# A change to a kernel

A Trainium2 kernel in raw Bass. Each change is traced through the code before it is run; then its result is given, and at the end why.

## The inputs

The reference program's inputs, by name, type and shape:

~~~text
x: float32 [4, 1024, 256]
ctx_1024: float32 [4, 77, 256]
fside_BxS_0: float32 [4, 1024]
mask_BxS2_bk0: bool [4, 77]
L0_xattn_ln_gamma: float32 [256]
L0_xattn_null_kv: float32 [2, 64]
L0_xattn_Wq: float32 [256, 512]
L0_xattn_Wkv: float32 [256, 1024]
L0_xattn_Wo: float32 [512, 256]
L0_xattn_out_gamma: float32 [256]
L0_xattn_w_gate: float32 [256, 8]
L0_xattn_w1: float32 [8, 256, 1024]
L0_xattn_w2: float32 [8, 1024, 256]
L0_ffn_gate_w: float32 [8, 256]
L0_ffn_W1: float32 [8, 256, 1024]
L0_ffn_b1: float32 [8, 1024]
L0_ffn_W2: float32 [8, 1024, 256]
L0_ffn_b2: float32 [8, 256]
L0_ffn_sW1: float32 [256, 1024]
L0_ffn_sb1: float32 [1024]
L0_ffn_sW2: float32 [1024, 256]
L0_ffn_sb2: float32 [256]
~~~

## The kernel

This version passes the check below. Parts that the changes do not touch are left out, as marked.

~~~python
from contextlib import ExitStack
import concourse.bass as bass
from concourse import mybir
F32 = mybir.dt.float32
I32 = mybir.dt.int32
U8 = mybir.dt.uint8
ALU = mybir.AluOpType
ACT = mybir.ActivationFunctionType
AX = mybir.AxisListType
ds = bass.ds
P = 128
B, N, D = 4, 1024, 256
KC = D // P
NCTX = 77
NK = NCTX + 1
H, DH = 8, 64
NQ = H * DH // P
SK = H * NK
PK = 640
PC = PK // P
E = 8
# ... lines 22 to 25 left out
T = B * N
NT = T // P
NP_ = NT // 2
TPB = N // P
R = 2 * P
RW = 272
# ... lines 32 to 35 left out
G2 = (2 * T + E * (R - 1)) // R
S2 = G2 * R
SPARE = 2 * P
S1ROWS = S1 + 2 * T
EPS = 1e-5
FMAX = 3.4028234663852886e38
RSQRT_SEED = 1597463007.0
def build(nc, io):
    with ExitStack() as ctx:
        def sb(name, shape, dt=F32):
            return ctx.enter_context(nc.sbuf_tensor(name, shape, dt))
        def sem(name):
            return ctx.enter_context(nc.semaphore(name))
        bank = [ctx.enter_context(nc.psum_tensor(f"bank{i}", [P, 512], F32)) for i in range(8)]
        xs1 = nc.dram_tensor("xs1", [S1ROWS, RW], F32).ap()
        xs2 = nc.dram_tensor("xs2", [S2, RW], F32).ap()
        xn2 = nc.dram_tensor("xn2", [T, D], F32).ap()
        acc1 = nc.dram_tensor("acc1", [T + SPARE, D], F32).ap()
        out = io["out"]
        X = sb("X", [P, NT, D])
        AR = sb("AR", [P, NT, RW])
        ident = sb("ident", [P, P])
# ... lines 58 to 62 left out
        iota_256k = sb("iota_256k", [P, NT // 2])
        iota_t = sb("iota_t", [P, G2])
        iota_e = sb("iota_e", [P, E])
# ... lines 66 to 69 left out
        ogam = sb("ogam", [P, D])
# ... lines 71 to 76 left out
        wg2 = sb("wg2", [P, KC, E])
# ... lines 78 to 84 left out
        VW = area2[:, :].rearrange("p (b c d) -> p b c d", b=B, c=PC)
# ... lines 86 to 91 left out
        ctxT = area3[:, 4096:4712].rearrange("p (k n) -> p k n", k=KC)
        score = [[area3[:, PK * (2 * i + u):PK * (2 * i + u + 1)] for u in range(2)] for i in range(2)]
        pT = [area3[:, PK * (4 + u):PK * (5 + u)].rearrange("p (c n) -> p c n", c=PC) for u in range(2)]
        b1b = [sb(f"b1b{i}", [P, FC]) for i in range(2)]
# ... lines 96 to 117 stand in the diff
        SCN = sb("SCN", [P, 2, E, NT])
        POS = sb("POS", [P, 2, NT, E])
# ... lines 120 to 145 stand in the diff
             "probT_ps", "probT_ready"))
        dve_self = sem("dve_self")
        rt_sub, rt_exp, rt_hot, rt_pos, rt_done = (sem(n) for n in ("rt_sub", "rt_exp", "rt_hot", "rt_pos", "rt_done"))
        rows_out, rows_out2 = sem("rows_out"), sem("rows_out2")
        x_rows = [sem(f"x_rows{i}") for i in range(2)]
        meta_in = [sem(f"meta_in{i}") for i in range(2)]
        w1_in = [sem(f"w1_in{i}") for i in range(2)]
        w2_in = [sem(f"w2_in{i}") for i in range(2)]
        shared_out = [sem(f"shared_out{i}") for i in range(2)]
        xT_ps, xT_ready, h_ps, h_ready, y_ps, y_ready, added1, added2 = (sem(n) for n in (
# ... lines 156 to 163 stand in the diff
        block = ctx.enter_context(nc.Block())
        def rows(dram, g, width=D):
            return dram[ds(g * R, R), 0:width].rearrange("(h p) d -> p h d", p=P)
        def run_steps(eng, step, lo, first, last, hi, chain=None, per=0):
            for s in range(lo, first):
                step(s, s % 2)
            with eng.Fori(first // 2, last // 2) as i:
                if chain:
                    chain.enter((i - first // 2) * per)
                step(2 * i, 0)
                step(2 * i + 1, 1)
                if chain:
                    chain.leave((last - first) // 2, per)
            for s in range(last, hi):
                step(s, s % 2)
        def wait_apart(eng, cell, own, n):
            eng.wait_ge(own, n)
            eng.tensor_tensor(cell[:, 1:2], cell[:, 0:1], cell[:, 0:1], ALU.add)
        class Chain:
            def __init__(self, eng, own):
                self.eng, self.own, self.n, self.base = eng, own, 0, 0
            def link(self, ins, scratch=None):
                ins.then_inc(self.own, 1)
                self.n += 1
                if scratch:
                    wait_apart(self.eng, scratch, self.own, self.base + self.n)
                else:
                    self.eng.wait_ge(self.own, self.base + self.n)
# ... lines 192 to 196 left out
        def known(s, least):
            return not isinstance(s, int) or s >= least
        def below(s, end):
            return not isinstance(s, int) or s < end
        @block.sync
        def _(sp):
            def par(dst, src):
                sp.dma_start(dst, src).then_inc(par_in, 16)
# ... lines 205 to 212 left out
            for b in range(B):
                sp.dma_start(X[:, b * TPB:(b + 1) * TPB, :],
                             io["x"][b * N:(b + 1) * N, :].rearrange("(t p) d -> p t d", p=P)).then_inc(x_in, 16)
            par(ogam[:], io["out_g"].partition_broadcast(P))
            par(sb2[:], io["sb2"].partition_broadcast(P))
            par(prob[:], io["probs"])
# ... lines 219 to 228 stand in the diff
                sp.dma_start(w2b[wb], io[name][ds(e, 1), :, :].rearrange("o p (c d) -> p (o c) d", c=FC)).then_inc(w2_in[wb], 16)
            sp.wait_ge(att_ps, NP_)
# ... lines 231 to 233 left out
            sp.wait_ge(rows_out, 16 * 2 * NT)
            def x_load(g, par, src):
                if known(g, 2):
                    sp.wait_ge(xT_ps, g - 1)
                sp.dma_start(xr[par][:], src).then_inc(x_rows[par], 16)
            for g in range(8):
                x_load(g, g % 2, rows(xs1, g))
            with sp.Fori(1, E // 2) as i:
                for h in range(2):
# ... lines 243 to 246 left out
                    for k in range(4):
                        x_load(8 * i + 4 * h + k, k % 2, rows(xs1, 8 * i + 4 * h + k))
            sp.wait_ge(h_ps, 4 * (G1 - 4))
            w1_load(0, "sW1", 0)
            sp.wait_ge(y_ps, G1 - 4)
# ... lines 252 to 267 stand in the diff
                sp.wait_ge(y_ready, G1 + t + 1)
                sp.dma_start(rows(out, t), y[par][:]).then_inc(shared_out[par], 16)
            def shared_step(t, par):
                x_load(G1 + t + 2, par, rows(xn2, t + 2))
                shared_store(t, par)
            run_steps(sp, shared_step, 0, 0, GS - 2, GS - 2)
            sp.wait_ge(rt_done, 2)
            sp.wait_ge(rows_out2, 16 * 2 * NT)
            def routed_w(t, wb):
# ... lines 277 to 281 left out
                sp.dma_start(b1b[wb][:], io["b1"][ds(e, 1), :, :].rearrange("o p c -> p (o c)")).then_inc(w1_in[wb], 16)
# ... lines 283 to 285 left out
                sp.dma_start(b2b[wb][:], io["b2"][ds(e, 1), :].broadcast_to([P, D])).then_inc(w2_in[wb], 16)
# ... lines 287 to 293 left out
            last = G2 - 2 - G2 % 2
            run_steps(sp, routed_step, 0, 2, last, G2 - 2)
            routed_w(G2 - 1, (G2 - 2) % 2)
            sp.wait_ge(added2, 32 * G2)
# ... lines 298 to 304 stand in the diff
            pe.wait_ge(par_in, 16 * NPAR)
            for kv in range(2):
                for q in range(NQ):
                    for k in range(KC):
# ... lines 309 to 313 left out
            for b in range(B):
                for k in range(KC):
                    n = b * KC + k
                    if n >= 2:
                        pe.wait_ge(m_ev, n - 1)
# ... lines 319 to 334 left out
            pe.wait_ge(m_ev, B * KC)
            pe.wait_ge(vw_ev, B * 3)
            pe.wait_ge(consts, NCONST)
            def transposes(dst, src, done):
                for u in range(2):
                    for k in range(KC):
                        last = nc.tensor.transpose(dst[:, (u * KC + k) * P:(u * KC + k + 1) * P],
# ... lines 342 to 348 stand in the diff
                    if known(s, 1) or u:
                        pe.wait_ge(score_ready, 2 * s + u)
                    for half in range(2):
                        for k in range(KC):
                            last = mm(bank[1 + half][:, 0:SK // 2], tT[:, u, k, :],
                                      MQ[:, ds(s // 4, 1), k, half * SK // 2:(half + 1) * SK // 2].rearrange("p b c -> p (b c)"),
# ... lines 355 to 400 stand in the diff
                mm(banks[1], ones[:], OH[:, 0:w, :, :].rearrange("p k j e -> p (k j e)"), start=True,
                   stop=True).then_inc(rt_pos, 1)
# ... lines 403 to 447 left out
            with pe.Fori(1, E // 2 - 1) as i:
                moe1_pair(i)
# ... lines 450 to 466 stand in the diff
                first_product(g, par, 0, 16 * 5 if isinstance(t, int) and t == 0 else None)
                if known(t, 1):
# ... lines 469 to 488 left out
        def _(act):
            A_ = nc.scalar.activation
            act.wait_ge(consts, NCONST)
            for dram, n in ((xs1, G1), (xs2, G2)):
                for h in range(2):
                    act.dma_start(dram[0:n * R, :].rearrange("(n h p) c -> h p n c", h=2, p=P)[h],
                                  fill[:, h, :].unsqueeze(1).broadcast_to([P, n, RW])).then_inc(filled, 16)
            act.dma_start(acc1[T:T + SPARE, :].rearrange("(h p) d -> p h d", p=P), fill[:, :, 0:D]).then_inc(filled, 16)
            act.dma_start(out[T:T + SPARE, :].rearrange("(h p) d -> p h d", p=P), fill[:, :, 0:D]).then_inc(filled, 16)
# ... lines 498 to 507 left out
            for n in range(B * 3):
                b, c = n // 3, 2 * (n % 3)
                w = min(2, PC - c)
# ... lines 511 to 541 stand in the diff
            route_exp(1)
            def x_turn(g, par):
# ... lines 544 to 546 left out
                A_(xT[par].rearrange("p k r -> p (k r)"), bank[0][:], ACT.Copy).then_inc(xT_ready, 1)
# ... lines 548 to 564 left out
            run_steps(act, moe1_step, 0, 2, G1 - 2, G1)
            def x2_tanh(s, par):
# ... lines 567 to 578 stand in the diff
                hidden(G1 + t, par, sb1)
            x_turn(G1, 0)
            run_steps(act, shared_step, 0, 2, GS, GS)
# ... lines 582 to 588 left out
        def _(v):
            ve = nc.vector
            chain = Chain(v, dve_self)
# ... lines 592 to 608 stand in the diff
            v.wait_ge(kv_ps, 1)
            for q in range(NQ):
                k = bank[q][:, 0:B * NCTX].rearrange("p (b n) -> p b n", b=B)
                ve.tensor_copy(KB[0:DH, :, q, 1:NK], k[0:DH])
                ve.tensor_copy(KB[DH:P, :, q, NK + 1:2 * NK], k[DH:P])
# ... lines 614 to 620 stand in the diff
                    last = ve.tensor_scalar(MQ[:, b, k, half * SK // 2:(half + 1) * SK // 2],
# ... lines 622 to 635 stand in the diff
                        v.wait_ge(probT_ps, 2 * (s - 2) + u + 1)
                    sc = score[par][u]
                    for half in range(2):
# ... lines 639 to 707 stand in the diff
                return a.unsqueeze(1).broadcast_to([P, NT, E])
# ... lines 709 to 715 left out
            def softmax(n):
                link(ve.tensor_reduce(mx, LG[:], AX.X, ALU.max))
                ve.tensor_tensor(RA[:], LG[:], bc(mx), ALU.subtract).then_inc(rt_sub, 1)
# ... lines 719 to 735 left out
            v.wait_ge(gate_ready, NP_)
# ... lines 737 to 774 left out
            ve.tensor_copy(t1, t0).then_inc(rt_done, 1)
# ... lines 776 to 782 left out
            def moe1_out(g, k, e):
# ... lines 784 to 787 left out
                scale_out(g, par, free, 16 * (g // 2 + 1), lambda u: meta[par][:, u, ds(e, 1)])
            for g in range(8):
                moe1_out(g, g, g // 4)
# ... lines 791 to 823 stand in the diff
            link(ve.scalar_tensor_tensor(RA[:], hot1, -2.0, RA[:], ALU.mult, ALU.add))
# ... lines 825 to 828 left out
            ve.tensor_tensor(OH[:, 0], OH[:, 0], OH[:, 1], ALU.add).then_inc(rt_hot, 1)
            both, hot1 = OH[:, 0], POS[:, 1]
            def shared_out_step(t, par):
                v.wait_ge(y_ps, G1 + t + 1)
                v.wait_ge(c_bias, t + 1)
                if known(t, 2):
                    v.wait_ge(shared_out[par], 16 * (t // 2))
                ve.tensor_tensor(y[par][:], bank[5 + par][:].rearrange("p (u d) -> p u d", u=2), X[:, ds(2 * t, 2), :],
                                 ALU.add).then_inc(y_ready, 1)
# ... lines 838 to 843 left out
            link(ve.tensor_tensor_scan(SCN[:, 0].rearrange("p e j -> p (e j)"), TO[:, 1].rearrange("p e j -> p (e j)"),
                                       tot.rearrange("p e j -> p (e j)"), 0.0, ALU.mult, ALU.add))
            count, tiles, end, start, off = (e8[:, i, :] for i in range(5))
# ... lines 847 to 855 stand in the diff
            link(ve.tensor_tensor(POS[:, 0], POS[:, 0], te(off), ALU.add))
            pick(p1, hot1, POS[:, 0])
            pick(p2, hot2, POS[:, 0])
            link(ve.tensor_copy(slot[0][:], p1))
# ... lines 860 to 869 stand in the diff
                g = M2 + t
                v.wait_ge(meta_in[par], 16 * (G1 // 2 + t // 2 + 1))
                link(ve.tensor_tensor(wsel[:], meta[par][:, :, 0:E], OHT[:, ds(t, 1), :].broadcast_to([P, 2, E]), ALU.mult))
# ... lines 873 to 886 left out
        def _(pool):
            po = nc.gpsimd
            tiles_done = pool.alloc_register("tiles_done")
            po.memset(area[:, 0:2496], 0.0).then_inc(kb_zero, 1)
            po.memset(area[:, 2496:6592], 0.0).then_inc(kb_zero, 1)
# ... lines 892 to 897 left out
            def iota(dst, pattern, base=0, mult=0, wait=False):
                const(po.iota(dst, pattern, base=base, channel_multiplier=mult, allow_small_or_imprecise_dtypes=True), wait)
# ... lines 900 to 915 left out
            po.memset(AR[:, :, CID:RW], 0.0).then_inc(kb_zero, 1)
            po.memset(seg1[:], 1.0).then_inc(kb_zero, 1)
            pool.wait_ge(kb_zero, 4)
# ... lines 919 to 943 stand in the diff
                        po.indirect_dma_start(dram, bass.IndirectOffsetOnAxis(ap=slot[k][:, j:j + 1], axis=0),
                                              AR[:, j, :], None).then_inc(done, 16)
            def scatter_add(dram, par, done):
# ... lines 947 to 958 stand in the diff
            def tile_step(n, dram, sums, first, done):
                def step(t, par):
                    if known(t, 2):
                        pool.wait_ge(done, 32 * (t - 1))
                    if below(t, n):
# ... lines 964 to 982 stand in the diff
            for i in range(2):
                pool.wait_ge(shared_out[i], 16 * GS // 2)
            run_steps(pool, tile_step(G2, xs2, out, M2, added2), 0, 2, G2 - G2 % 2, G2 + 1)
# ... lines 986 to 1028 left out
~~~

## The check

Each version is built for the chip and then run in the instruction-level simulator with its race detector on. The run must end, and the outputs must be finite and agree with the reference within bounds. A version can fail by a data race, a semaphore race, a deadlock, NaN or inf, wrong values, a read of memory that it has not written, or a refusal by the build. The simulator fills memory that was never written with NaN and refuses most reads of bytes that still belong to an earlier tile.

## Change 1, to the kernel above

~~~diff
--- before.py
+++ after.py
@@ -96,22 +96,23 @@
         b2b = [sb(f"b2b{i}", [P, D]) for i in range(2)]
         text = [sb(f"text{i}", [P, 2, D]) for i in range(2)]
         tT = sb("tT", [P, 2, KC, P])
-        z = sb("z", [P, 2, D])
+        z = [sb(f"z{i}", [P, 2, D]) for i in range(2)]
         act_a = [sb(f"act_a{i}", [P, 2, D]) for i in range(2)]
         aT = sb("aT", [P, 2, KC, P])
-        smax = [sb(f"smax{u}", [P, H]) for u in range(2)]
+        xnT = [aT, tT]
+        smax = [[sb(f"smax{i}{u}", [P, H]) for u in range(2)] for i in range(2)]
         ssum = [sb(f"ssum{u}", [P, H]) for u in range(2)]
         srec = [sb(f"srec{u}", [P, H]) for u in range(2)]
-        st6 = sb("st6", [P, 4, 6])
-        mv_in = sb("mv_in", [P, 2, 2])
+        st6 = sb("st6", [P, 2, 6])
         mv_out = sb("mv_out", [P, 2, 2])
-        var = sb("var", [P, 6])
-        rstd = sb("rstd", [P, 6])
-        nwt = sb("nwt", [P, 6])
-        rsc = sb("rsc", [P, 2])
+        var = sb("var", [P, 2])
+        rstd = sb("rstd", [P, 2])
+        nwt = sb("nwt", [P, 2])
+        ln = sb("ln", [P, 7, NT])
         LG = sb("LG", [P, NT, E])
         RA = sb("RA", [P, NT, E])
         RB = sb("RB", [P, NT, E])
+        rows6 = RB[:, :, 0:6]
         RT = sb("RT", [P, NT, E])
         OH = sb("OH", [P, 2, NT, E])
         TO = sb("TO", [P, 2, E, NT])
@@ -120,26 +121,28 @@
         v32 = sb("v32", [P, 16, NT])
         m1c = sb("m1c", [P, B, E])
         slot = [sb(f"slot{k}", [P, NT], I32) for k in range(2)]
-        cmp = sb("cmp", [P, E, NT // 2])
+        cmp = TO[:].rearrange("p k e j -> p (k e j)")[:, 0:E * NT // 2].rearrange("p (e n) -> p e n", e=E)
         e8 = sb("e8", [P, 5, E])
         OHT = sb("OHT", [P, G2, E])
-        oht2 = sb("oht2", [P, G2, E])
+        oht2 = SCN[:].rearrange("p k e j -> p (k e j)")[:, 0:G2 * E].rearrange("p (t e) -> p t e", e=E)
         eidf = sb("eidf", [P, G2])
         eid = sb("eid", [P, G2], I32)
         cell_v = sb("cell_v", [P, 2])
-        xr = [sb(f"xr{i}", [P, 2, D]) for i in range(2)]
+        xr = text
         meta = [sb(f"meta{i}", [P, 2, E + 1]) for i in range(2)]
         y = [sb(f"y{i}", [P, 2, D]) for i in range(2)]
-        yb = sb("yb", [P, 2, D])
+        yb = z[0]
         wsel = sb("wsel", [P, 2, E])
         wv = sb("wv", [P, 2])
         x_in, par_in, filled, consts, kb_zero = sem("x_in"), sem("par_in"), sem("filled"), sem("consts"), sem("kb_zero")
         kv_ps, k_ev, v_ev, m_ps, m_ev, vw_ps, vw_ev, maskb_ready = (sem(n) for n in (
             "kv_ps", "k_ev", "v_ev", "m_ps", "m_ev", "vw_ps", "vw_ev", "maskb_ready"))
-        (text_ready, textT_ps, textT_ready, att_ps, z_ready, rstd_ready, tanh_ready, a_ready, text_kept, a_kept,
-         aT_ps, aT_ready, gate_ps, gate_ready, acc_init) = (sem(n) for n in (
+        (text_ready, textT_ps, textT_ready, att_ps, z_ready, rstd_ready, tanh_ready, a_ready,
+         aT_ps, aT_ready, gate_ps, gate_ready) = (sem(n) for n in (
              "text_ready", "textT_ps", "textT_ready", "att_ps", "z_ready", "rstd_ready", "tanh_ready", "a_ready",
-             "text_kept", "a_kept", "aT_ps", "aT_ready", "gate_ps", "gate_ready", "acc_init"))
+             "aT_ps", "aT_ready", "gate_ps", "gate_ready"))
+        text_kept = [sem(f"text_kept{i}") for i in range(2)]
+        a_kept = [sem(f"a_kept{i}") for i in range(2)]
         (score_ps, score_ready, max_ready, sub_ready, exp_ready, rec_ready, prob_ready, probT_ps,
          probT_ready) = (sem(n) for n in (
              "score_ps", "score_ready", "max_ready", "sub_ready", "exp_ready", "rec_ready", "prob_ready",
@@ -156,8 +159,8 @@
             "xT_ps", "xT_ready", "h_ps", "h_ready", "y_ps", "y_ready", "added1", "added2"))
         acc_in = [sem(f"acc_in{i}") for i in range(2)]
         xn_out = [sem(f"xn_out{i}") for i in range(2)]
-        c_tanh, c_norm, c_kept, c_bias, c_x, cT_ps, cT_ready, cg_ps, cg_ready = (sem(n) for n in (
-            "c_tanh", "c_norm", "c_kept", "c_bias", "c_x", "cT_ps", "cT_ready", "cg_ps", "cg_ready"))
+        c_tanh, c_norm, c_stat, c_bias, c_x, cT_ps, cT_ready, cg_ps, cg_ready = (sem(n) for n in (
+            "c_tanh", "c_norm", "c_stat", "c_bias", "c_x", "cT_ps", "cT_ready", "cg_ps", "cg_ready"))
         NPAR = 14
         NCONST = 12
         M2 = G1 + GS
@@ -219,10 +222,15 @@
             par(wg1[:], io["wg1"].rearrange("(k p) n -> p k n", p=P))
             par(wg2[:], io["wg2"].rearrange("(k p) n -> p k n", p=P))
             par(sb1[:], io["sb1"])
-            def init_step(s, _):
-                sp.wait_ge(a_kept, s + 1)
-                sp.dma_start(rows(acc1, s), AR[:, ds(2 * s, 2), 0:D]).then_inc(acc_init, 16)
-            run_steps(sp, init_step, 0, 0, NP_, NP_)
+            def copy_step(s, par):
+                if below(s, NP_):
+                    sp.wait_ge(text_ready, s + 1)
+                    sp.dma_start(AR[:, ds(2 * s, 2), 0:D], text[par][:]).then_inc(text_kept[par], 16)
+                if known(s, 3):
+                    sp.wait_ge(a_ready, s - 2)
+                    sp.dma_start(AR[:, ds(2 * s - 6, 2), 0:D], act_a[1 - par][:]).then_inc(a_kept[1 - par], 16)
+                    sp.dma_start(rows(acc1, s - 3), act_a[1 - par][:]).then_inc(a_kept[1 - par], 16)
+            run_steps(sp, copy_step, 0, 4, NP_, NP_ + 3)
             def w1_load(e, name, wb):
                 sp.dma_start(w1b[wb], io[name][ds(e, 1), :, :].rearrange("o p (k f) -> p (o k) f", k=KC)).then_inc(w1_in[wb], 16)
             def w2_load(e, name, wb):
@@ -252,16 +260,18 @@
             w2_load(0, "sW2", 0)
             sp.wait_ge(added1, 32 * G1)
             def acc_step(s, par):
-                if below(s, NP_):
-                    if known(s, 2):
-                        sp.wait_ge(c_x, s - 1)
-                    sp.dma_start(y[par][:], rows(acc1, s)).then_inc(acc_in[par], 16)
-                if known(s, 1):
-                    sp.wait_ge(c_norm, s)
-                    sp.dma_start(rows(xn2, s - 1), text[1 - par][:]).then_inc(xn_out[1 - par], 16)
-            run_steps(sp, acc_step, 0, 2, NP_, NP_ + 1)
+                if known(s, 2):
+                    sp.wait_ge(c_x, s - 1)
+                sp.dma_start(y[par][:], rows(acc1, s)).then_inc(acc_in[par], 16)
+            run_steps(sp, acc_step, 0, 2, NP_, NP_)
+            def xn_step(s, par):
+                sp.wait_ge(c_norm, s + 1)
+                sp.dma_start(rows(xn2, s), text[par][:]).then_inc(xn_out[par], 16)
+                sp.dma_start(AR[:, ds(2 * s, 2), 0:D], text[par][:]).then_inc(xn_out[par], 16)
+            run_steps(sp, xn_step, 0, 0, NP_, NP_)
             for i in range(2):
-                sp.wait_ge(xn_out[i], 16 * NP_ // 2)
+                sp.wait_ge(xn_out[i], 32 * NP_ // 2)
+            sp.wait_ge(cT_ps, NP_)
             for t in range(2):
                 x_load(G1 + t, t, rows(xn2, t))
             def shared_store(t, par):
@@ -298,7 +308,6 @@
             for i in range(2):
                 sp.wait_ge(shared_out[i], 16 * GS // 2)
             sp.wait_ge(filled, 16 * 6)
-            sp.wait_ge(acc_init, 16 * NP_)
         @block.tensor
         def _(pe):
             mm = nc.tensor.matmul
@@ -342,7 +351,7 @@
                                                    src[:, u, k * P:(k + 1) * P], ident[:])
                 last.then_inc(done, 1)
             def att_step(s, par):
-                A, Bs, C = below(s, NP_), known(s, 1) and below(s, NP_ + 1), known(s, 2)
+                A, Bs, C = known(s, 0) and below(s, NP_), known(s, 2) and below(s, NP_ + 2), known(s, 3)
                 def scores(u):
                     if u == 0:
                         pe.wait_ge(textT_ready, s + 1)
@@ -355,46 +364,48 @@
                                       start=(k == 0), stop=(k == KC - 1))
                     last.then_inc(score_ps, 1)
                 def prob_t(u):
-                    pe.wait_ge(prob_ready, 2 * (s - 1) + u + 1)
+                    pe.wait_ge(prob_ready, 2 * (s - 2) + u + 1)
                     for c in range(PC):
                         last = nc.tensor.transpose(bank[3 + c // 4][:, (c % 4) * P:(c % 4 + 1) * P],
-                                                   score[1 - par][u][:, c * P:(c + 1) * P], ident[:])
+                                                   score[par][u][:, c * P:(c + 1) * P], ident[:])
                     last.then_inc(probT_ps, 1)
                 def attend(u):
-                    pe.wait_ge(probT_ready, 2 * (s - 1) + u + 1)
-                    if u == 0 and known(s, 2):
-                        pe.wait_ge(z_ready, s - 1)
+                    pe.wait_ge(probT_ready, 2 * (s - 2) + u + 1)
+                    if u == 0 and known(s, 3):
+                        pe.wait_ge(z_ready, s - 2)
                     for c in range(PC):
                         last = mm(bank[5][:, u * D:(u + 1) * D], pT[u][:, c, :],
-                                  VW[:, ds((s - 1) // 4, 1), c, :].rearrange("p b d -> p (b d)"),
+                                  VW[:, ds((s - 2) // 4, 1), c, :].rearrange("p b d -> p (b d)"),
                                   start=(c == 0), stop=(c == PC - 1))
                     if u:
                         last.then_inc(att_ps, 1)
-                if A:
-                    pe.wait_ge(text_ready, s + 1)
-                    transposes(bank[0], text[par], textT_ps)
-                    scores(0)
                 if Bs:
                     prob_t(0)
+                if A:
+                    scores(0)
                 if C:
-                    pe.wait_ge(a_ready, s - 1)
-                    transposes(bank[6], act_a[par], aT_ps)
-                    pe.wait_ge(aT_ready, s - 1)
-                    if known(s, 3):
-                        pe.wait_ge(gate_ready, s - 2)
+                    pe.wait_ge(a_ready, s - 2)
+                    transposes(bank[6], act_a[1 - par], aT_ps)
+                if Bs:
+                    attend(0)
+                    prob_t(1)
+                if A:
+                    scores(1)
+                if C:
+                    pe.wait_ge(aT_ready, s - 2)
+                    if known(s, 4):
+                        pe.wait_ge(gate_ready, s - 3)
                     for u in range(2):
                         for k in range(KC):
                             last = mm(bank[7][:, u * E:(u + 1) * E], aT[:, u, k, :], wg1[:, k, :],
                                       start=(k == 0), stop=(k == KC - 1))
                     last.then_inc(gate_ps, 1)
-                if Bs:
-                    attend(0)
-                    prob_t(1)
-                if A:
-                    scores(1)
+                if below(s, NP_ - 1):
+                    pe.wait_ge(text_ready, s + 2)
+                    transposes(bank[0], text[1 - par], textT_ps)
                 if Bs:
                     attend(1)
-            run_steps(pe, att_step, 0, 4, 14, NP_ + 2)
+            run_steps(pe, att_step, -1, 6, 14, NP_ + 3)
             def count_slots(n, w, banks):
                 pe.wait_ge(rt_hot, n)
                 mm(banks[0], upper[:], OH[:, 0:w, :, :].rearrange("p k j e -> p (k j e)"), start=True, stop=True)
@@ -450,17 +461,21 @@
             moe1_pair(E // 2 - 1)
             second_product(G1 - 1, 1, 1, None)
             def x2_step(s, par):
-                pe.wait_ge(c_norm, s + 1)
-                transposes(bank[0], text[par], cT_ps)
-                pe.wait_ge(cT_ready, s + 1)
+                if below(s, NP_):
+                    pe.wait_ge(c_norm, s + 1)
+                    if known(s, 1):
+                        pe.wait_ge(cT_ready, s)
+                    transposes(bank[0] if par == 0 else bank[6], text[par], cT_ps)
                 if known(s, 1):
-                    pe.wait_ge(cg_ready, s)
-                for u in range(2):
-                    for k in range(KC):
-                        last = mm(bank[7][:, u * E:(u + 1) * E], aT[:, u, k, :], wg2[:, k, :],
-                                  start=(k == 0), stop=(k == KC - 1))
-                last.then_inc(cg_ps, 1)
-            run_steps(pe, x2_step, 0, 2, NP_, NP_)
+                    pe.wait_ge(cT_ready, s)
+                    if known(s, 2):
+                        pe.wait_ge(cg_ready, s - 1)
+                    for u in range(2):
+                        for k in range(KC):
+                            last = mm(bank[7][:, u * E:(u + 1) * E], xnT[1 - par][:, u, k, :], wg2[:, k, :],
+                                      start=(k == 0), stop=(k == KC - 1))
+                    last.then_inc(cg_ps, 1)
+            run_steps(pe, x2_step, 0, 2, NP_, NP_ + 1)
             def shared_step(t, par):
                 g = G1 + t
                 x_turn(g + 1, 1 - par)
@@ -511,31 +526,34 @@
                 act.wait_ge(vw_ps, n + 1)
                 A_(VW[:, b, c:c + w, :].rearrange("p c d -> p (c d)"), bank[4 + n % 4][:, 0:w * D], ACT.Copy).then_inc(vw_ev, 1)
             def att_step(s, par):
-                A, Bs, C = below(s, NP_), known(s, 1) and below(s, NP_ + 1), known(s, 2)
+                A, Bs, C = known(s, 0) and below(s, NP_), known(s, 2) and below(s, NP_ + 2), known(s, 3)
                 def prob_t(u):
-                    act.wait_ge(probT_ps, 2 * (s - 1) + u + 1)
+                    act.wait_ge(probT_ps, 2 * (s - 2) + u + 1)
                     A_(pT[u][:, 0:4, :].rearrange("p c n -> p (c n)"), bank[3][:], ACT.Copy)
                     A_(pT[u][:, 4, :], bank[4][:, 0:P], ACT.Copy).then_inc(probT_ready, 1)
-                if A:
-                    act.wait_ge(textT_ps, s + 1)
-                    A_(tT[:].rearrange("p u k n -> p (u k n)"), bank[0][:], ACT.Copy).then_inc(textT_ready, 1)
+                def exps(u):
+                    act.wait_ge(sub_ready, 2 * s + u + 1)
+                    A_(score[par][u][:, 0:SK], score[par][u][:, 0:SK], ACT.Exp).then_inc(exp_ready, 1)
                 if Bs:
                     prob_t(0)
                 if C:
-                    act.wait_ge(aT_ps, s - 1)
+                    act.wait_ge(aT_ps, s - 2)
                     A_(aT[:].rearrange("p u k n -> p (u k n)"), bank[6][:], ACT.Copy).then_inc(aT_ready, 1)
+                if A:
+                    exps(0)
                 if Bs:
                     prob_t(1)
+                if below(s, NP_ - 1):
+                    act.wait_ge(textT_ps, s + 2)
+                    A_(tT[:].rearrange("p u k n -> p (u k n)"), bank[0][:], ACT.Copy).then_inc(textT_ready, 1)
                 if A:
+                    exps(1)
+                if Bs:
+                    act.wait_ge(rstd_ready, s - 1)
                     for u in range(2):
-                        act.wait_ge(sub_ready, 2 * s + u + 1)
-                        A_(score[par][u][:, 0:SK], score[par][u][:, 0:SK], ACT.Exp).then_inc(exp_ready, 1)
-                if Bs:
-                    act.wait_ge(rstd_ready, s)
-                    for u in range(2):
-                        last = A_(z[:, u, :], z[:, u, :], ACT.Tanh, scale=rstd[:, 4 + u:5 + u])
+                        last = A_(z[par][:, u, :], z[par][:, u, :], ACT.Tanh, scale=rstd[:, u:u + 1])
                     last.then_inc(tanh_ready, 1)
-            run_steps(act, att_step, 0, 4, 14, NP_ + 2)
+            run_steps(act, att_step, -1, 6, 14, NP_ + 3)
             def route_exp(n):
                 act.wait_ge(rt_sub, n)
                 A_(RA[:], RA[:], ACT.Exp).then_inc(rt_exp, 1)
@@ -567,12 +585,12 @@
                 act.wait_ge(acc_in[par], 16 * (s // 2 + 1))
                 A_(y[par][:], y[par][:], ACT.Tanh).then_inc(c_tanh, 1)
             def x2_step(s, par):
-                if below(s, NP_ - 1):
-                    x2_tanh(s + 1, 1 - par)
                 act.wait_ge(cT_ps, s + 1)
-                A_(aT[:].rearrange("p u k n -> p (u k n)"), bank[0][:], ACT.Copy).then_inc(cT_ready, 1)
-            x2_tanh(0, 0)
-            run_steps(act, x2_step, 0, 2, NP_ - 2, NP_)
+                if known(s, 2):
+                    act.wait_ge(cg_ps, s - 1)
+                A_(xnT[par][:].rearrange("p u k n -> p (u k n)"), bank[0 if par == 0 else 6][:], ACT.Copy).then_inc(cT_ready, 1)
+            run_steps(act, x2_tanh, 0, 0, NP_, NP_)
+            run_steps(act, x2_step, 0, 2, NP_, NP_)
             route_exp(2)
             def shared_step(t, par):
                 x_turn(G1 + t + 1, 1 - par)
@@ -592,17 +610,28 @@
             link = chain.link
             scratch = cell_v
             link(ve.memset(cell_v[:], 0.0))
-            def rsqrt(c0, c1):
-                x, r, t = var[:, c0:c1], rstd[:, c0:c1], nwt[:, c0:c1]
+            def rsqrt(r, x, t):
                 link(ve.tensor_scalar(t.bitcast(I32), x.bitcast(I32), 1, None, ALU.logical_shift_right))
                 link(ve.tensor_scalar(r.bitcast(I32), t.bitcast(I32), -1.0, RSQRT_SEED, ALU.mult, ALU.add))
                 for k in range(3):
                     link(ve.scalar_tensor_tensor(t, r, -0.5, r, ALU.mult, ALU.mult))
                     link(ve.tensor_tensor(t, t, x, ALU.mult))
                     link(ve.scalar_tensor_tensor(r, t, 1.5, r, ALU.add, ALU.mult))
+            mean, r1, rsc, t_a, t_b, t_c, t_d = (ln[:, i, :] for i in range(7))
+            def row_stats(rows6):
+                m_e, v_e, m_o, v_o = (rows6[:, :, i] for i in (1, 2, 4, 5))
+                link(ve.tensor_tensor(t_a, m_e, m_o, ALU.subtract))
+                link(ve.tensor_tensor(t_b, m_e, m_o, ALU.add))
+                link(ve.tensor_scalar(mean, t_b, 0.5, None, ALU.mult))
+                link(ve.scalar_tensor_tensor(t_b, t_a, 0.25, t_a, ALU.mult, ALU.mult))
+                link(ve.tensor_tensor(t_c, v_e, v_o, ALU.add))
+                link(ve.scalar_tensor_tensor(t_a, t_c, 1.0 / D, t_b, ALU.mult, ALU.add))
+            def row(t):
+                return X[:, ds(t, 1), :].rearrange("p o d -> p (o d)")
+            def normed(t, u, dst):
+                return ve.tensor_scalar(dst, row(t), ln[:, 0, ds(t, 1)], ln[:, 1, ds(t, 1)], ALU.subtract, ALU.mult)
             v.wait_ge(par_in, 16 * NPAR)
             v.wait_ge(kb_zero, 2)
-            link(ve.memset(var[:], 1.0))
             link(ve.memset(maskb[:], 0.0))
             ve.tensor_scalar(maskb[:, :, 1:NK], mask8[:].rearrange("p (b n) -> p b n", b=B), FMAX, -FMAX, ALU.mult,
                              ALU.add).then_inc(maskb_ready, 1)
@@ -614,7 +643,10 @@
                 ve.tensor_copy(KB[0:DH, :, q, 0], nullc[0:DH, 0:1].broadcast_to([DH, B]))
                 last = ve.tensor_copy(KB[DH:P, :, q, NK], nullc[DH:P, 0:1].broadcast_to([DH, B]))
             last.then_inc(k_ev, 1)
+            v.wait_ge(x_in, 16 * B)
             for n in range(B * KC):
+                for t in range(NT // 8 * n, NT // 8 * (n + 1)):
+                    last = ve.bn_stats(rows6[:, t, :], X[:, t, :])
                 b, k = n // KC, n % KC
                 v.wait_ge(m_ps, n + 1)
                 for half in range(2):
@@ -622,14 +654,22 @@
                                             bank[2 * (n % 2) + half][:, 0:SK // 2], gcol[:, k:k + 1], float(DH) ** -0.5,
                                             ALU.mult, ALU.mult)
                 last.then_inc(m_ev, 1)
-            v.wait_ge(x_in, 16 * B)
+            v.wait_ge(m_ev, B * KC)
+            row_stats(rows6)
+            link(ve.tensor_scalar(t_b, t_a, EPS, None, ALU.add))
+            rsqrt(r1, t_b, t_c)
+            link(ve.tensor_scalar(t_a, t_a, 1.0 + EPS, EPS * EPS, ALU.mult, ALU.add))
+            rsqrt(t_d, t_a, t_c)
+            link(ve.tensor_tensor(t_a, r1, t_d, ALU.mult))
+            link(ve.tensor_tensor(rsc, t_a, t_b, ALU.mult))
             v.wait_ge(vw_ps, B * 3)
             for i in range(2):
                 for u in range(2):
                     link(ve.memset(score[i][u][:, SK:PK], 0.0))
             def att_step(s, par):
                 A, L = known(s, 0) and below(s, NP_), below(s, NP_ - 1)
-                Bs, C = known(s, 1) and below(s, NP_ + 1), known(s, 2)
+                M = known(s, 1) and below(s, NP_ + 1)
+                Bs, C = known(s, 2) and below(s, NP_ + 2), known(s, 3)
                 def mask_and_max(u):
                     v.wait_ge(score_ps, 2 * s + u + 1)
                     if known(s, 2):
@@ -639,69 +679,58 @@
                         c = slice(half * SK // 2, (half + 1) * SK // 2)
                         last = ve.scalar_tensor_tensor(
                             sc[:, c].rearrange("p (h n) -> p h n", n=NK),
-                            bank[1 + half][:, 0:SK // 2].rearrange("p (h n) -> p h n", n=NK), rsc[:, u:u + 1],
+                            bank[1 + half][:, 0:SK // 2].rearrange("p (h n) -> p h n", n=NK), ln[:, 2, ds(2 * s + u, 1)],
                             maskb[:, ds(s // 4, 1), :].broadcast_to([P, H // 2, NK]), ALU.mult, ALU.add)
                     last.then_inc(score_ready, 1)
                     v.wait_ge(score_ready, 2 * s + u + 1)
-                    ve.tensor_reduce(smax[u][:], sc[:, 0:SK].rearrange("p (h n) -> p h n", n=NK), AX.X,
+                    ve.tensor_reduce(smax[par][u][:], sc[:, 0:SK].rearrange("p (h n) -> p h n", n=NK), AX.X,
                                      ALU.max).then_inc(max_ready, 1)
-                if C:
-                    v.wait_ge(tanh_ready, s - 1)
-                    v.wait_ge(text_kept, s - 1)
-                    if known(s, 4):
-                        v.wait_ge(aT_ps, s - 3)
-                        v.wait_ge(a_kept, s - 3)
-                    ve.tensor_tensor(act_a[par][:], z[:], AR[:, ds(2 * s - 4, 2), 0:D], ALU.add).then_inc(a_ready, 1)
-                if A:
-                    mask_and_max(0)
-                if C:
-                    v.wait_ge(gate_ps, s - 1)
-                    ve.tensor_copy(LG[:, ds(2 * s - 4, 2), :], bank[7][:, 0:2 * E].rearrange("p (u e) -> p u e", u=2))\
-                      .then_inc(gate_ready, 1)
-                if L:
-                    for u in range(2):
-                        link(ve.bn_stats(st6[:, u, :], X[:, ds(2 * s + 2 + u, 1), :].rearrange("p o d -> p (o d)")), scratch)
-                        link(ve.bn_aggr(mv_in[:, u, :], st6[:, u, :]), scratch)
-                if A:
-                    mask_and_max(1)
-                if Bs:
-                    wait_apart(v, scratch, att_ps, s)
-                    for u in range(2):
-                        link(ve.bn_stats(st6[:, 2 + u, :], bank[5][:, u * D:(u + 1) * D]), scratch)
-                        link(ve.bn_aggr(mv_out[:, u, :], st6[:, 2 + u, :]), scratch)
-                    for u in range(2):
-                        last = ve.scalar_tensor_tensor(z[:, u, :], bank[5][:, u * D:(u + 1) * D], mv_out[:, u, 0:1], ogam[:],
-                                                       ALU.subtract, ALU.mult)
-                    last.then_inc(z_ready, 1)
-                if L:
-                    ve.tensor_scalar(var[:, 0:2], mv_in[:, :, 1], EPS, None, ALU.add)
-                    link(ve.tensor_scalar(var[:, 2:4], mv_in[:, :, 1], 1.0 + EPS, EPS * EPS, ALU.mult, ALU.add))
-                if Bs:
-                    link(ve.tensor_scalar(var[:, 4:6], mv_out[:, :, 1], EPS, None, ALU.add))
-                if L or Bs:
-                    rsqrt(0, 6)
-                if Bs:
-                    ve.tensor_copy(nwt[:, 4:6], rstd[:, 4:6]).then_inc(rstd_ready, 1)
+                def sums(u):
+                    v.wait_ge(exp_ready, 2 * s - 1 + u)
+                    link(ve.tensor_reduce(ssum[u][:], score[1 - par][u][:, 0:SK].rearrange("p (h n) -> p h n", n=NK), AX.X,
+                                          ALU.add))
+                    if known(s, 2):
+                        v.wait_ge(prob_ready, 2 * s - 3 + u)
+                    ve.reciprocal(srec[u][:], ssum[u][:]).then_inc(rec_ready, 1)
                 if L:
                     if known(s, 1):
                         v.wait_ge(textT_ps, s)
-                        v.wait_ge(text_kept, s)
+                        v.wait_ge(text_kept[1 - par], 16 * ((s - 1) // 2 + 1))
                     for u in range(2):
-                        last = ve.tensor_scalar(text[1 - par][:, u, :],
-                                                X[:, ds(2 * s + 2 + u, 1), :].rearrange("p o d -> p (o d)"),
-                                                mv_in[:, u, 0:1], rstd[:, u:u + 1], ALU.subtract, ALU.mult)
+                        last = normed(2 * s + 2 + u, u, text[1 - par][:, u, :])
                     last.then_inc(text_ready, 1)
-                    link(ve.tensor_tensor(rsc[:], rstd[:, 2:4], rstd[:, 0:2], ALU.mult))
-                    link(ve.tensor_tensor(rsc[:], rsc[:], var[:, 0:2], ALU.mult))
                 if A:
+                    mask_and_max(0)
+                if M:
+                    sums(0)
+                if A:
+                    mask_and_max(1)
+                if M:
+                    sums(1)
+                if C:
+                    v.wait_ge(gate_ps, s - 2)
+                    ve.tensor_copy(LG[:, ds(2 * s - 6, 2), :], bank[7][:, 0:2 * E].rearrange("p (u e) -> p u e", u=2))\
+                      .then_inc(gate_ready, 1)
+                if Bs:
+                    wait_apart(v, scratch, att_ps, s - 1)
                     for u in range(2):
-                        v.wait_ge(exp_ready, 2 * s + u + 1)
-                        link(ve.tensor_reduce(ssum[u][:], score[par][u][:, 0:SK].rearrange("p (h n) -> p h n", n=NK), AX.X,
-                                              ALU.add))
-                        if known(s, 1):
-                            v.wait_ge(prob_ready, 2 * s - 1 + u)
-                        ve.reciprocal(srec[u][:], ssum[u][:]).then_inc(rec_ready, 1)
-            run_steps(v, att_step, -1, 4, 14, NP_ + 2, chain, 2 * 25)
+                        last = ve.bn_stats(st6[:, u, :], bank[5][:, u * D:(u + 1) * D])
+                    link(last, scratch)
+                    for u in range(2):
+                        last = ve.bn_aggr(mv_out[:, u, :], st6[:, u, :])
+                    link(last)
+                    if known(s, 4):
+                        v.wait_ge(a_ready, s - 3)
+                    for u in range(2):
+                        last = ve.scalar_tensor_tensor(z[par][:, u, :], bank[5][:, u * D:(u + 1) * D], mv_out[:, u, 0:1],
+                                                       ogam[:], ALU.subtract, ALU.mult)
+                    last.then_inc(z_ready, 1)
+                    link(ve.tensor_scalar(var[:], mv_out[:, :, 1], EPS, None, ALU.add))
+                    if known(s, 3):
+                        v.wait_ge(tanh_ready, s - 2)
+                    rsqrt(rstd[:], var[:], nwt[:])
+                    ve.tensor_copy(nwt[:], rstd[:]).then_inc(rstd_ready, 1)
+            run_steps(v, att_step, -1, 6, 14, NP_ + 3, chain, 2 * 16)
             def bc(a):
                 return a.unsqueeze(2).broadcast_to([P, NT, E])
             def te(a):
@@ -791,33 +820,32 @@
             with v.Fori(1, E // 2) as i:
                 for k in range(8):
                     moe1_out(8 * i + k, k, 2 * i + k // 4)
-            def x2_step(s, par):
+            def x2_sum(s, par):
                 v.wait_ge(c_tanh, s + 1)
                 xp = X[:, ds(2 * s, 2), :]
                 ve.tensor_tensor(xp, xp, y[par][:], ALU.add).then_inc(c_x, 1)
                 wait_apart(v, scratch, c_x, s + 1)
                 for u in range(2):
-                    xu = X[:, ds(2 * s + u, 1), :].rearrange("p o d -> p (o d)")
-                    link(ve.bn_stats(st6[:, u, :], xu), scratch)
-                    link(ve.bn_aggr(mv_in[:, u, :], st6[:, u, :]), scratch)
-                link(ve.tensor_scalar(var[:, 0:2], mv_in[:, :, 1], EPS, None, ALU.add))
-                rsqrt(0, 2)
+                    last = ve.bn_stats(rows6[:, ds(2 * s + u, 1), :].rearrange("p o d -> p (o d)"), row(2 * s + u))
+                last.then_inc(c_stat, 1)
+            run_steps(v, x2_sum, 0, 0, NP_, NP_)
+            v.wait_ge(c_stat, NP_)
+            row_stats(rows6)
+            link(ve.tensor_scalar(t_b, t_a, EPS, None, ALU.add))
+            rsqrt(r1, t_b, t_c)
+            def x2_step(s, par):
+                if below(s, NP_):
+                    if known(s, 2):
+                        v.wait_ge(cT_ps, s - 1)
+                        v.wait_ge(xn_out[par], 32 * (s // 2))
+                    for u in range(2):
+                        last = normed(2 * s + u, u, text[par][:, u, :])
+                    last.then_inc(c_norm, 1)
                 if known(s, 2):
-                    v.wait_ge(cT_ps, s - 1)
-                    v.wait_ge(c_kept, s - 1)
-                    v.wait_ge(xn_out[par], 16 * (s // 2))
-                for u in range(2):
-                    xu = X[:, ds(2 * s + u, 1), :].rearrange("p o d -> p (o d)")
-                    last = ve.tensor_scalar(text[par][:, u, :], xu, mv_in[:, u, 0:1], rstd[:, u:u + 1], ALU.subtract, ALU.mult)
-                last.then_inc(c_norm, 1)
-                if known(s, 1):
-                    x2_logits(s - 1)
-            def x2_logits(s):
-                v.wait_ge(cg_ps, s + 1)
-                ve.tensor_copy(LG[:, ds(2 * s, 2), :], bank[7][:, 0:2 * E].rearrange("p (u e) -> p u e", u=2))\
-                  .then_inc(cg_ready, 1)
-            run_steps(v, x2_step, 0, 2, NP_, NP_, chain, 2 * 16)
-            x2_logits(NP_ - 1)
+                    v.wait_ge(cg_ps, s - 1)
+                    ve.tensor_copy(LG[:, ds(2 * s - 4, 2), :], bank[7][:, 0:2 * E].rearrange("p (u e) -> p u e", u=2))\
+                      .then_inc(cg_ready, 1)
+            run_steps(v, x2_step, 0, 2, NP_, NP_ + 2)
             v.wait_ge(cg_ready, NP_)
             softmax(2)
             top(RA[:], g1, hot1)
@@ -847,9 +875,9 @@
             link(ve.tensor_copy(count, SCN[:, 0, :, NT - 1]))
             link(ve.tensor_tensor(SCN[:, 0], SCN[:, 0], tot, ALU.subtract))
             link(ve.tensor_tensor(POS[:, 0], pos, SCN[:, 0].rearrange("p e j -> p j e"), ALU.add))
-            link(ve.tensor_tensor(cmp[:], iota_256k[:].unsqueeze(1).broadcast_to([P, E, NT // 2]),
+            link(ve.tensor_tensor(cmp, iota_256k[:].unsqueeze(1).broadcast_to([P, E, NT // 2]),
                                   count.unsqueeze(2).broadcast_to([P, E, NT // 2]), ALU.is_lt))
-            link(ve.tensor_reduce(tiles, cmp[:], AX.X, ALU.add))
+            link(ve.tensor_reduce(tiles, cmp, AX.X, ALU.add))
             link(ve.tensor_tensor_scan(end, ones[:, 0:E], tiles, 0.0, ALU.mult, ALU.add))
             link(ve.tensor_tensor(start, end, tiles, ALU.subtract))
             link(ve.tensor_scalar(off, start, float(R), None, ALU.mult))
@@ -860,10 +888,10 @@
             link(ve.tensor_copy(slot[1][:], p2))
             it = iota_t[:].unsqueeze(2).broadcast_to([P, G2, E])
             link(ve.tensor_tensor(OHT[:], it, start.unsqueeze(1).broadcast_to([P, G2, E]), ALU.is_ge))
-            link(ve.tensor_tensor(oht2[:], it, end.unsqueeze(1).broadcast_to([P, G2, E]), ALU.is_lt))
-            link(ve.tensor_tensor(OHT[:], OHT[:], oht2[:], ALU.mult))
-            link(ve.tensor_tensor(oht2[:], OHT[:], iota_e[:].unsqueeze(1).broadcast_to([P, G2, E]), ALU.mult))
-            link(ve.tensor_reduce(eidf[:], oht2[:], AX.X, ALU.add))
+            link(ve.tensor_tensor(oht2, it, end.unsqueeze(1).broadcast_to([P, G2, E]), ALU.is_lt))
+            link(ve.tensor_tensor(OHT[:], OHT[:], oht2, ALU.mult))
+            link(ve.tensor_tensor(oht2, OHT[:], iota_e[:].unsqueeze(1).broadcast_to([P, G2, E]), ALU.mult))
+            link(ve.tensor_reduce(eidf[:], oht2, AX.X, ALU.add))
             ve.tensor_copy(eid[:], eidf[:]).then_inc(rt_done, 1)
             run_steps(v, shared_out_step, 1, 2, GS, GS)
             def routed_out(t, par):
@@ -919,25 +947,25 @@
             po.memset(seg1[:].rearrange("p (s j) -> p s j", j=TPB)[:, :, 0:1], 0.0)
             po.iota(AR[:, :, CID:CID + 1].rearrange("p j o -> p (j o)").bitcast(I32), [[P, NT]], base=0, channel_multiplier=1)
             def att_step(s, par):
-                A, L, C = known(s, 0) and below(s, NP_), below(s, NP_ - 1), known(s, 2)
+                A, M, C = below(s, NP_), known(s, 1) and below(s, NP_ + 1), known(s, 3)
+                def heads(op, sc, col):
+                    sc = sc[:, 0:SK].rearrange("p (h n) -> p h n", n=NK)
+                    return po.tensor_tensor(sc, sc, col[:].unsqueeze(2).broadcast_to([P, H, NK]), op)
                 if C:
-                    pool.wait_ge(a_ready, s - 1)
-                    po.tensor_copy(AR[:, ds(2 * s - 4, 2), 0:D], act_a[par][:]).then_inc(a_kept, 1)
-                def heads(op, u, col):
-                    sc = score[par][u][:, 0:SK].rearrange("p (h n) -> p h n", n=NK)
-                    return po.tensor_tensor(sc, sc, col[u][:].unsqueeze(2).broadcast_to([P, H, NK]), op)
-                if A:
-                    for u in range(2):
+                    if known(s, 5):
+                        pool.wait_ge(aT_ps, s - 4)
+                        pool.wait_ge(a_kept[1 - par], 32 * ((s - 5) // 2 + 1))
+                    pool.wait_ge(text_kept[1 - par], 16 * ((s - 3) // 2 + 1))
+                    pool.wait_ge(tanh_ready, s - 2)
+                    po.tensor_tensor(act_a[1 - par][:], z[1 - par][:], AR[:, ds(2 * s - 6, 2), 0:D], ALU.add).then_inc(a_ready, 1)
+                for u in range(2):
+                    if A:
                         pool.wait_ge(max_ready, 2 * s + u + 1)
-                        heads(ALU.subtract, u, smax).then_inc(sub_ready, 1)
-                if L:
-                    pool.wait_ge(text_ready, s + 2)
-                    po.tensor_copy(AR[:, ds(2 * s + 2, 2), 0:D], text[1 - par][:]).then_inc(text_kept, 1)
-                if A:
-                    for u in range(2):
-                        pool.wait_ge(rec_ready, 2 * s + u + 1)
-                        heads(ALU.mult, u, srec).then_inc(prob_ready, 1)
-            run_steps(pool, att_step, -1, 4, 14, NP_ + 2)
+                        heads(ALU.subtract, score[par][u], smax[par][u]).then_inc(sub_ready, 1)
+                    if M:
+                        pool.wait_ge(rec_ready, 2 * s - 1 + u)
+                        heads(ALU.mult, score[1 - par][u], srec[u]).then_inc(prob_ready, 1)
+            run_steps(pool, att_step, 0, 6, NP_, NP_ + 3)
             def scatter_rows(dram, done):
                 for j in range(NT):
                     for k in range(2):
@@ -947,12 +975,12 @@
                 for u in range(2):
                     po.indirect_dma_start(dram, bass.IndirectOffsetOnAxis(ap=meta[par][:, u, E:E + 1].bitcast(I32), axis=0),
                                           y[par][:, u, :], None, compute_op=ALU.add).then_inc(done, 16)
-            pool.wait_ge(a_kept, NP_)
+            for i in range(2):
+                pool.wait_ge(a_kept[i], 32 * NP_ // 2)
             pool.wait_ge(rt_done, 1)
             pool.wait_ge(filled, 16 * 6)
             scatter_rows(xs1, rows_out)
             pool.wait_ge(rows_out, 16 * 2 * NT)
-            pool.wait_ge(acc_init, 16 * NP_)
             def meta_load(dram, g, par, base):
                 po.dma_start(meta[par][:], dram[ds(g * R, R), D:D + E + 1].rearrange("(h p) d -> p h d", p=P))\
                   .then_inc(meta_in[par], 16)
@@ -964,19 +992,19 @@
                         meta_load(dram, t, par, 0)
                     if known(t, 1):
                         pool.reg_mov(tiles_done, first + t)
-                        pool.wait_ge(a_kept, NP_)
+                        pool.wait_ge(rt_done, 1)
                         pool.wait_ge(y_ready, tiles_done)
                         scatter_add(sums, 1 - par, done)
                 return step
             run_steps(pool, tile_step(G1, xs1, acc1, 0, added1), 0, 2, G1, G1 + 1)
             pool.wait_ge(added1, 32 * G1)
-            def x2_step(s, par):
-                pool.wait_ge(c_norm, s + 1)
-                po.tensor_copy(AR[:, ds(2 * s, 2), 0:D], text[par][:]).then_inc(c_kept, 1)
+            pool.wait_ge(c_norm, NP_)
+            def x2_bias(s, par):
                 xp = X[:, ds(2 * s, 2), :]
                 po.tensor_tensor(xp, xp, sb2[:].unsqueeze(1).broadcast_to([P, 2, D]), ALU.add).then_inc(c_bias, 1)
-            run_steps(pool, x2_step, 0, 0, NP_, NP_)
-            pool.wait_ge(c_kept, NP_)
+            run_steps(pool, x2_bias, 0, 0, NP_, NP_)
+            for i in range(2):
+                pool.wait_ge(xn_out[i], 32 * NP_ // 2)
             pool.wait_ge(rt_done, 2)
             scatter_rows(xs2, rows_out2)
             pool.wait_ge(rows_out2, 16 * 2 * NT)
~~~

### Trace

1. The diff, in order.
 - Buffers: `z` and `smax` doubled. `st6`, `var`, `rstd`, `nwt` shrink and `mv_in` goes. New `ln` [P,7,NT]; `rows6` lies in RB, `cmp` in TO, `oht2` in SCN; `xr = text`, `yb = z[0]`, `xnT = [aT, tT]`.
 - Semaphores: `text_kept` and `a_kept` become DMA pairs; `acc_init` and `c_kept` go; `c_stat` is new.
 - SP: `copy_step` copies text to AR, act_a to AR and act_a to acc1. `acc_step` is split from `xn_step`.
 - PE, ACT, DVE, Pool: attention goes from three stages to four (tiles s, s-1, s-2, s-3).
 - DVE: statistics for all rows at once (`row_stats`).
 - x2: sums, then norms; transposes alternate banks 0 and 6.
 - Pool: does the residual add; waits replaced; `x2_bias`.

2. Sizes: T=4096, NT=32, NP_=16, G2=39. New space is 2048 B (z), 64 B (smax) and 896 B (ln). Dropped are xr (4096 B), yb (2048 B), oht2 (1248 B) and cmp (512 B). SBUF shrinks.

3. Statistics. `bn_stats(rows6[:, t, :], X[:, t, :])` covers t=4n..4n+3 for n=0..7, all 32, after `x_in` 16*B. `m_ev` on the later MQ write is waited before `row_stats`. t_a = (v_e+v_o)/256 + 0.25(m_e-m_o)^2 is the variance if fields 2 and 5 are count times variance. Then rsc = r1·t_d·(var+EPS), the old product. Every dependent operation is linked. The old `var` memset is not missed: `var` is now [P,2] and written whole.

4. Text slots. DVE step s writes tile s+1 to `text[1-par]`. Step -1 writes text[0] and step 0 text[1], no wait needed. Step 1 writes text[0] after `textT_ps` 1 and `text_kept[0]` 16. Step 6 writes tile 7 after `textT_ps` 6 and `text_kept[1]` 16*3=48, tiles 1, 3 and 5. Step 14 writes tile 15. Can a later DMA on the same semaphore fill the count? Tile 7's copy needs `text_ready` 8, after that wait, so no.

5. PE's text. Step s waits `text_ready` s+2 and transposes tile s+1 into bank 0. Bank 0's old contents were copied: `scores(0)` waited `textT_ready` s+1. ACT overwrites tT after `textT_ps` s+2, which follows `scores(1)`; the Trainium skill (TensorE) says matmuls complete in program order, so tT's readers are done. At -1, bank 0 is free by `m_ev` B*KC.

6. Scores and probabilities. `mask_and_max(u)` overwrites `score[par][u]` after `probT_ps` 2(s-2)+u+1, which also means Pool finished with smax of tile s-2. `sums(u)` waits `exp_ready` 2s-1+u = 2(s-1)+u+1, tile s-1. srec is reused after `prob_ready` 2s-3+u, tile s-2. Pool's `rec_ready` 2s-1+u matches. PE's prob_t(u) for tile s-2 reads `score[par]`, the right parity. Banks 3/4 are rewritten only after the preceding `attend` waited `probT_ready`.

7. z, bank 5 and rstd. DVE waits `att_ps` s-1 for tile s-2, and `a_ready` s-3 before overwriting z of tile s-4. PE's `attend(0)` waits `z_ready` s-2, so bank 5 was read. rstd is rewritten after `tanh_ready` s-2, tile s-3's tanh. ACT waits `rstd_ready` s-1. The bn_stats pair posts one increment on the last; DVE is strict FIFO and the link waits before bn_aggr, and again before mv_out is a pointer scalar.

8. The add. Pool at s=6 handles tile 3: `tanh_ready` 4, `text_kept[1]` 32 (tiles 1, 3), `a_kept[1]` 32 (tile 1, both DMAs), `aT_ps` 2. It writes act_a[1]. SP then waits `a_ready` 4 before overwriting AR[6:8], so Pool's read is finished. Two DMAs share `a_kept[1]`, but the next pair is issued only after Pool's full wait, so the skill's warning about partial counts does not bite. Last: s=18, tile 15; Pool waits 32*16//2=256 on each before scattering or accumulating, which covers acc1.

9. Gate. PE waits `a_ready` s-2, `aT_ready` s-2, `gate_ready` s-3. ACT's aT write follows `aT_ps` s-2, behind the previous gate matmul. LG gets 2s-6: 0 at s=3, 30 at s=18.

10. Is there a cycle? At step s, `scores(1)` needs `a_ready` s-2 (Pool's first action), which needs `tanh_ready` s-2 (ACT, end of s-1), which needs `rstd_ready` s-2 (DVE, end of s-1), which needs `att_ps` s-2 (PE, s-1). All point back. Within s: DVE mask 0, PE `scores(1)`, DVE mask 1. Pool's prob(0) needs sums(0), ahead of mask 1 on DVE. ACT's `textT_ps` s+2 needs PE's gate part, which needs ACT's aT copy, issued earlier. SP step s waits `a_ready` s-2, and Pool there needs only copies from SP steps s-3 and s-2. No cycle.

11. Loop splits and chain. PE, ACT, DVE: -1..5, loop 6..13, then 14..18. Step 14 makes tile 15's text; 15 does not. Pool and SP loop to 15, where A and M hold for every trip. Links per DVE step: 2 in sums, 3 around statistics, 11 in rsqrt, total 16; `2 * 16` matches.

12. x2 sums. SP loads y[par] after `c_x` s-1. ACT runs all tanhs and DVE all sums before either turns to norms, and SP likewise. `c_stat` 16 is waited before `row_stats`. The rows6 view merges a size-one dimension, as the MQ operand also does.

13. x2 norms. DVE overwrites text[par] after `cT_ps` s-1 and `xn_out[par]` 32*(s//2): at s=2, 32 on slot 0, both DMAs of tile 0. PE at s=1 transposes to bank 6 after `cT_ready` 1, then multiplies tile 0 from xnT[0]=aT. ACT rewrites xnT[par] after `cg_ps` s-1. Bank 7 waits `cg_ready` s-1. PE's last trip, 16, does tile 15; DVE's 17 evacuates LG[30:32].

14. Does `xr = text` break? The xs1 loads follow `rows_out`, which follows Pool's last text_kept waits. First x2 norms follow `added1`. Shared loads of G1 and G1+1 wait both `xn_out` at 256 and the new `cT_ps` 16, so every reader of text is done.

15. Other aliases. `yb = z[0]` is written, in left-out lines, by the expert stage, which descends from Pool's scatter after the last add. `cmp` fills 128 floats of TO[:,0] after the printed subtraction of `tot`. `oht2` takes 312 of SCN's 512 floats after the printed picks; count, start and end sit in e8. Where left-out lines use RB, TO or rebind names such as `r1` cannot be checked.

16. x2 bias. Pool changes X only after `c_norm` 16, so DVE's reads are over, and `shared_out_step` waits `c_bias`. Scatter to xs2 waits `xn_out` 256 twice, then `rt_done` 2. Replacing the `a_kept` wait by `rt_done` in `tile_step` loses nothing: Pool already waited both.

17. Weighing: no printed line yields a fault. The riskiest new access is text serving as xr while `xn_step` DMAs and PE transposes read it; `sp.wait_ge(cT_ps, NP_)` with the two `xn_out` waits closes it. What remains is the hidden uses of the aliased buffers. The forecast is a pass.

Verdict before the run: it passes the check (chance of passing: 84 in 100).

### Result

The version passed the check.

## Why change 1 passed

A near version failed with a data race:

~~~text
RaceCondition: Single-core race (core 0)
WRITE(smax1) without proper synchronization with prior op READ(smax1) which is Pool instruction #26, but this WRITE is only synchronized with Pool instructions through #25.
Prior Instruction I-5958 :  PL TensorTensor wait:S[max_ready]>=2 out=[dt.float32@area3_set+640:[[4712, 128], [1, 624]]] in=[dt.float32@area3_set+640:[[4712, 128], [1, 624]], dt.float32@smax1_set:[[8, 128], [1, 8], [0, 78]]] op=AluOpType.subtract  update:S[sub_ready]++1
[cut]
~~~

From that version to this one:

~~~diff
--- before.py
+++ after.py
@@ -101,5 +101,5 @@
         aT = sb("aT", [P, 2, KC, P])
         xnT = [aT, tT]
-        smax = [sb(f"smax{u}", [P, H]) for u in range(2)]
+        smax = [[sb(f"smax{i}{u}", [P, H]) for u in range(2)] for i in range(2)]
         ssum = [sb(f"ssum{u}", [P, H]) for u in range(2)]
         srec = [sb(f"srec{u}", [P, H]) for u in range(2)]
@@ -684,5 +684,5 @@
                     last.then_inc(score_ready, 1)
                     v.wait_ge(score_ready, 2 * s + u + 1)
-                    ve.tensor_reduce(smax[u][:], sc[:, 0:SK].rearrange("p (h n) -> p h n", n=NK), AX.X,
+                    ve.tensor_reduce(smax[par][u][:], sc[:, 0:SK].rearrange("p (h n) -> p h n", n=NK), AX.X,
                                      ALU.max).then_inc(max_ready, 1)
                 def sums(u):
@@ -962,5 +962,5 @@
                     if A:
                         pool.wait_ge(max_ready, 2 * s + u + 1)
-                        heads(ALU.subtract, score[par][u], smax[u]).then_inc(sub_ready, 1)
+                        heads(ALU.subtract, score[par][u], smax[par][u]).then_inc(sub_ready, 1)
                     if M:
                         pool.wait_ge(rec_ready, 2 * s - 1 + u)
~~~

The easiest place to break was `smax`. The change moves the DVE wait on `exp_ready` from the same step into the next one, in `sums(u)`.

With one `smax[u]`, DVE at step s overwrites what Pool reads for tile s-1. `smax[0]` is covered: `score_ps` 2s+1 follows `textT_ready` s+1, which ACT posts after `exps(0)` of tile s-1, so after `sub_ready` 2s-1. `smax[1]` is not at step 1: `exps(1)` comes after that copy, and `sums(0)` waits only `exp_ready` 2s-1. From step 2 on, `probT_ps` 2(s-2)+2 covers it even with one pair, because Pool's multiply for tile s-2, u=1, is issued after its subtract for tile s-1, u=1; at step 1 `known(s, 2)` leaves that wait out.

The message fits. It names `smax1`, read by the Pool subtract with `wait:S[max_ready]>=2`, tile 0 with u=1. The write, step 1's `tensor_reduce` by the argument above, is ordered only through Pool #25.

With `smax[par][u]` the earlier reader is tile s-2. `v.wait_ge(probT_ps, 2 * (s - 2) + u + 1)` covers it: `probT_ps` follows `prob_ready`, whose multiply waited `rec_ready`, behind `exp_ready` and that tile's `sub_ready`.

The kernel before the change needed one pair, since DVE waited `exp_ready` 2s+u+1 before leaving step s. The rule, that a write must be ordered after every earlier read of the bytes, is the message's; the waits are the code's.

The trace in hindsight. The forecast was right. Step 6 decided it: the wait `probT_ps` 2(s-2)+u+1 "also means Pool finished with smax of tile s-2". That is the protection the second pair relies on, though the step does not say why one pair would fail, and step 17 ranks `text` serving as `xr` as the riskiest access instead. Step 15 left the aliases `yb`, `cmp` and `oht2` partly on left-out lines, and step 3 guessed the contents of fields 2 and 5 of `bn_stats`; the pass settles these for the simulator. Nothing was run on a chip.

To carry over. When a software pipeline gains a stage and a consumer's wait moves to the next step, check each small side buffer, per half `u`, for whether the next write is still ordered after the other engine's last read. One half may be covered by another engine's queue order while the other is not.
